# A change to a kernel

A Trainium2 kernel in raw Bass. Each change is traced through the code before it is run; then its result is given, and at the end why.

## The inputs

From the reference program:

~~~python
kernel_name = 'mk_audio_tower_d1_tok_audfeat256_r4_9af0e5'
~~~

The reference program's inputs, by name, type and shape:

~~~text
x: float32 [128, 125, 64]
L0_tok_w: float32 [5, 1, 64]
L0_tok_b: float32 [64]
L0_tok_gamma: float32 [64]
L0_tok_beta: float32 [64]
L0_tok_alpha: float32 [64]
L0_attn_A_log: float32 [16]
L0_attn_D_param: float32 [64]
L0_attn_scale: float32 [64]
L0_attn_W_dt: float32 [64, 64]
L0_attn_b_dt: float32 [64]
L0_attn_W_B: float32 [16, 64]
L0_attn_b_B: float32 [16]
L0_attn_W_C: float32 [16, 64]
L0_attn_b_C: float32 [16]
L0_ffn_Wr: float32 [64, 64]
L0_ffn_br: float32 [64]
L0_ffn_W1: float32 [64, 64, 128]
L0_ffn_b1: float32 [64, 128]
L0_ffn_W2: float32 [64, 128, 64]
L0_ffn_b2: float32 [64, 64]
~~~

## The kernel

This version passes the check below. Parts that the changes do not touch are left out, as marked.

~~~python
from contextlib import ExitStack
import concourse.bass as bass
from concourse import mybir
F32 = mybir.dt.float32
I32 = mybir.dt.int32
U32 = mybir.dt.uint32
U8 = mybir.dt.uint8
ALU = mybir.AluOpType
ACT = mybir.ActivationFunctionType
ET = mybir.EngineType
AX_X = mybir.AxisListType.X
P = 128
T_IN = 125
C = 64
TAPS = 5
L = 63
GL = 7
NG = L // GL
CHUNKS = 3
GPC = NG // CHUNKS
CL = GL * GPC
NGP = NG - 2
SL = 16
NSL = -(-L // SL)
PL = 8
NPL = -(-L // PL)
PUT = 3
PN = 2
N = 16
S = L + 1
DC = 16
NDC = C // DC
U = DC * S
BANK = 512
E = 64
HID = 128
TOK = P * L
ROW = 68
HALVES = ((0, 32), (32, L))
PAIRS = (2 * 32 + E) // 2
UNIT = 4
UNITS = -(-PAIRS // UNIT)
UROWS = 2 * UNIT * P
QG = 8
NQ = -(-L // QG)
QH = 4
PARTS = ((0, 8), (8, 24), (24, 32), (32, L))
QN = 3
EPS_GN = 0.001
EPS_LN = 1e-05
DT_MIN = 1e-19
DT_RESTART = 1e18
NPROJ = C + 2 * N
H_CR, HCP_CR, ADD_CR, G_CR, H2_CR = 4, 2, 2, 1, 1
RING = 4
XRING = 8
WRING = XRING + 15
YRING = 4
STEPS = -(-PAIRS // 2)
WROW = HID + C + 1
BLOCK = 4 * P * WROW
OUT = 3 * C
CQ = -(-L // 8)
IDS = 32
def slab(n):
    return slice(SL * n, min(SL * (n + 1), L))
def pairs_of(i):
    h, d = divmod(i, STEPS)
    return range(h * PAIRS + 2 * d, h * PAIRS + min(2 * d + 2, PAIRS))
def step_of(n):
    return n // PAIRS * STEPS + n % PAIRS // 2
def eight(g):
    return slice(PL * g, min(PL * (g + 1), L))
def span_of(g):
    return slice(QG * g, min(QG * (g + 1), L))
def part_of(g):
    return [QG * g < z for a, z in PARTS].index(True)
def groups_of(h):
    return range(QH * h, min(QH * (h + 1), NQ))
def unit_of(n):
    return (n // PAIRS) * UNITS + (n % PAIRS) // UNIT
def pool_upto(k):
    return k + 1 - dve_upto(k)
class Chain:
    def __init__(self, eng, sem, at=0):
        self.eng, self.sem, self.at = eng, sem, at
    def link(self, ins):
        ins.then_inc(self.sem, 1)
        self.at = self.at + 1
        self.eng.wait_ge(self.sem, self.at)
def build(nc, x, w, b, gamma, beta, alpha, A_log, D_param, scale, W_dt, b_dt, W_B, b_B, W_C, b_C,
          Wr, br, W1, b1, W2, b2, out):
    sorted_rows = [nc.dram_tensor(f"sorted_rows{k}", (UNITS * UROWS, C), F32, kind="Internal").ap() for k in range(2)]
    expert_out = [nc.dram_tensor(f"expert_out{k}", (UNITS * UROWS, C), F32, kind="Internal").ap() for k in range(2)]
    packed = nc.dram_tensor("packed", (E, P, WROW), F32, kind="Internal").ap()
    with ExitStack() as ctx:
        def sb(name, shape, dt=F32):
            return ctx.enter_context(nc.sbuf_tensor(name, shape, dt))
        def sem(name):
            return ctx.enter_context(nc.semaphore(name))
        XPAIRS = L + 2
        x_w1 = sb("x_w1", [P, XPAIRS * P])
        hg = sb("hg", [P, L, C])
        xp1 = sb("xp1", [P, L, ROW])
        dt_t = sb("dt_t", [P, C * S])
        xt = sb("xt", [P, XPAIRS * P])
        us_lg = sb("us_lg", [P, C * S])
        bc = sb("bc", [P, 2 * N, S])
        w_ring = sb("w_ring", [P, 4, U])
        hh_ring = sb("hh_ring", [P, 5, U])
        ident = sb("ident", [P, P])
        ident2 = sb("ident2", [P, C])
        ones = sb("ones", [P, P])
# ... lines 114 to 120 left out
        br_b = sb("br_b", [P, E])
        vecs = sb("vecs", [P, 6, C])
        a_log = sb("a_log", [P, N])
        a_exp = sb("a_exp", [P, 4, N])
        eps = sb("eps", [P, 3])
        stats = sb("stats", [P, NG, 6])
        gn = sb("gn", [P, 5])
        pad_rows = sb("pad_rows", [P, 2 * UNIT * C])
        mx = sb("mx", [P, L, 8])
# ... lines 130 to 145 left out
        b2w = sb("b2w", [P, P])
        uT = xt[0:C + 1, 0:3 * GL * P].rearrange("p (k n) -> p k n", k=3)
        dt = dt_t[:, :]
        up = xt[:, C * S:2 * C * S]
        us3 = us_lg[:, :].rearrange("p (d s) -> p d s", s=S)
        logits = us_lg[:, 0:L * E].rearrange("p (l e) -> p l e", e=E)
        hh_flat = hh_ring[:, :, :].rearrange("p k n -> p (k n)")
        wtap = hh_ring[:, 4, BANK:BANK + TAPS * C].rearrange("p (k d) -> p k d", d=C)
        ctmp = hh_ring[:, 4, 0:GL * C].rearrange("p (l d) -> p l d", d=C)
        gtmp = hh_flat[:, 0:2 * SL * C].rearrange("p (k l d) -> p k l d", k=2, d=C)
        h_gamma = xt[:, 0:L * C].rearrange("p (l d) -> p l d", d=C)
        xn_flat = xp1[:, :, :].rearrange("p l r -> p (l r)")
        xn = xn_flat[:, 0:(L + 1) * C].rearrange("p (l d) -> p l d", d=C)
        uP = x_w1[:, 0:PUT * PL // 2 * P].rearrange("p (k n) -> p k n", k=PUT)
        def runs(v, h):
            n = HALVES[h][1] - HALVES[h][0]
            return [v[:, E * n * c:E * n * (c + 1)].rearrange("p (e l) -> p e l", e=E) for c in range(2)]
        mask = [runs(hh_flat, 0), runs(xt[:, C * S:2 * C * S], 1)]
        w_flat = w_ring[:, :, :].rearrange("p k n -> p (k n)")
        tmp = w_flat
        tmp3 = tmp.rearrange("p (d s) -> p d s", s=S)
        dt3 = dt.rearrange("p (d s) -> p d s", s=S)
        rank = [runs(w_flat, 0), runs(xt, 1)]
        nT = xt[:, 0:3 * BANK].rearrange("p (k n) -> p k n", k=3)
        comb = [v.rearrange("p (l e) -> p l e", e=E) for v in (us_lg[:, 0:(L + 1) * E], hh_flat[:, 0:(L + 1) * E])]
        cT = w_flat[:, 0:2 * BANK].rearrange("p (k n) -> p k n", k=2)
        o = XRING * 2 * WROW
        w_places = [v[:, 2 * WROW * k:2 * WROW * (k + 1)].rearrange("p (t n) -> p t n", t=2)
                    for v, count in ((x_w1, XRING), (dt_t, 10), (bc[:, :, :].rearrange("p n s -> p (n s)"), 5))
                    for k in range(count)]
        rows_in = x_w1[:, o:o + RING * UNIT * P].rearrange("p (k q n) -> p k q n", k=RING, n=P)
        o += RING * UNIT * P
        xT_e = x_w1[:, o:o + 4 * P].rearrange("p (k q n) -> p k q n", k=2, n=P)
        o += 4 * P
        hT_e = x_w1[:, o:o + 8 * P].rearrange("p (k t q n) -> p k t q n", k=2, t=2, n=P)
        o += 8 * P
        y_e = x_w1[:, o:o + YRING * 4 * C].rearrange("p (k q t d) -> p k q t d", k=YRING, q=2, d=C)
        y1 = xt[:, 0:L * C].rearrange("p (l d) -> p l d", d=C)
        y2 = xt[:, L * C:2 * L * C].rearrange("p (l d) -> p l d", d=C)
        ps = ctx.enter_context(nc.psum_tensor("ps", [P, 8, BANK], F32))
        def banks(a, n):
            return ps[:, a:a + n, :].rearrange("p k n -> p (k n)")
        s_x = [sem(f"s_x{g}") for g in range(NG)]
        s_settled = sem("s_settled")
        s_xready = sem("s_xready")
        s_vecs = sem("s_vecs")
        s_wcol = sem("s_wcol")
# ... lines 193 to 200 left out
        s_wconv = sem("s_wconv")
        s_xT = sem("s_xT")
        s_xTc = sem("s_xTc")
        s_conv = sem("s_conv")
        s_y = sem("s_y")
        s_yq = sem("s_yq")
        s_wtap = sem("s_wtap")
        s_wT = sem("s_wT")
        s_wcat = sem("s_wcat")
        s_dve = sem("s_dve")
# ... lines 211 to 274 left out
        s_st = [sem(f"s_st{k}") for k in range(YRING)]
        s_yl = [[sem(f"s_yl{k}_{g}") for g in range(NQ)] for k in range(2)]
        s_comb = sem("s_comb")
        s_cT = sem("s_cT")
        s_cTc = sem("s_cTc")
        s_cb = sem("s_cb")
        s_cbc = sem("s_cbc")
        s_b2 = sem("s_b2")
        s_fin = sem("s_fin")
        s_out = sem("s_out")
        def h_buf(k):
            return hh_ring[:, k % 2, :].rearrange("p (d s) -> p d s", s=S)
        def hc_buf(k):
            return hh_ring[:, 2 + k % 2, :].rearrange("p (d s) -> p d s", s=S)
        def w_of(n):
            return w_places[n % WRING]
        def load_rows(eng, n):
            h, u = divmod(n, UNITS)
            eng.dma_start(rows_in[:, n % RING].rearrange("p q n -> p (q n)"),
                          sorted_rows[h][u * UROWS:(u + 1) * UROWS, :].rearrange("(p t) r -> p (t r)", t=2 * UNIT)
                          ).then_inc(s_rows[n % RING], 16)
        def settle(eng):
            eng.sem_inc(s_settled, 1)
        def experts(engine, g):
            return nc.values_load_multi_w_load_instructions(te[0:1, bass.ds(g, IDS)], engines=[engine],
                                                            min_val=0, max_val=(E - 1) * BLOCK,
                                                            skip_runtime_bounds_check_because="te is a count of experts, "
                                                            "clamped to E - 1, times the bytes of a block")[1]
        block = ctx.enter_context(nc.Block())
        @block.sync
        def _(sp):
            flat = x.rearrange("b t c -> b (t c)")
            cut = [0] + [min((2 * GL * (g + 1) + 2), T_IN) for g in range(NG - 1)] + [T_IN]
            sp.dma_start(wcol[0:C, 0:1], w[4, 0, :].rearrange("(c a) -> c a", a=1)).then_inc(s_wcol, 16)
            for g in range(NG):
                a, z = cut[g] * C, cut[g + 1] * C
                sp.dma_start(x_w1[:, P + a:P + z], flat[:, a:z]).then_inc(s_x[g], 16)
            for v in range(2):
                half = slice(v * C, (v + 1) * C)
                sp.dma_start(wst[0:C, half], W_dt).then_inc(s_wproj, 16)
                sp.dma_start(wst[C:C + N, half], W_B).then_inc(s_wproj, 16)
                sp.dma_start(wst[C + N:NPROJ, half], W_C).then_inc(s_wproj, 16)
            for g in range(NG):
                sp.wait_ge(s_x[g], 16)
                sp.sem_inc(s_xready, 1)
            sp.wait_ge(s_pool, 5)
            for k in range(2):
# ... lines 322 to 336 left out
            def load_weights(h, q, es):
                n = h * PAIRS + q
                if n >= WRING:
                    sp.wait_ge(s_yb, step_of(n - WRING) + 1)
                for t in range(2):
                    sp.dma_start(w_of(n)[:, t, :].bitcast(U8),
                                 blocks[bass.ds(es[t], BLOCK)].rearrange("(p n) -> p n", p=P)
                                 ).then_inc(s_win[n % WRING], 16)
            sp.wait_ge(s_pack, 16 * 4)
            sp.wait_ge(s_xT, NGP)
            for n in range(2 * PAIRS):
                h, q = n // PAIRS, n % PAIRS
# ... lines 349 to 366 left out
        def _(pool):
            ch = Chain(pool, s_pool)
            ch.link(pool.memset(ident[:, :], 0.0))
            ch.link(pool.memset(ident2[:, :], 0.0))
            pool.affine_select(out=ident[:, :], in_=ident[:, :], compare_op=ALU.not_equal, fill=1.0, base=0,
                               pattern=[[-1, P]], channel_multiplier=1).then_inc(s_ident, 1)
            for s in range(2):
# ... lines 374 to 377 left out
            ch.link(pool.memset(tri[:, :], 1.0))
            ch.link(pool.affine_select(out=tri[:, :], in_=tri[:, :], compare_op=ALU.is_gt, fill=0.0, base=0,
                                       pattern=[[1, P]], channel_multiplier=-1))
            pool.iota(iota_e_i[:, :], [[1, E]], base=0, channel_multiplier=0).then_inc(s_consts, 1)
            pool.iota(tile_no_i[:, :], [[P, 1]], base=0, channel_multiplier=1).then_inc(s_consts, 1)
            pool.memset(us3[:, :, 0:1], 0.0).then_inc(s_consts, 1)
            blocks = x_w1[:, :].rearrange("p (m h d) -> p m h d", h=2, d=C)
            def conv_here(g):
                a = GL * g
                y = hg[:, a:a + GL, :]
                for k in range(TAPS):
                    m = a + k // 2
                    out = y if k == 0 else ctmp
                    ch.link(pool.tensor_tensor(out, blocks[:, m:m + GL, k % 2, :],
                                               wtap[:, k:k + 1, :].broadcast_to([P, GL, C]), ALU.mult))
                    if k > 0:
                        ch.link(pool.tensor_tensor(y, y, ctmp, ALU.add))
                pool.wait_ge(s_vecs, 16 * 6)
                pool.tensor_tensor(y, y, vecs[:, 0:1, :].broadcast_to([P, GL, C]), ALU.add).then_inc(s_yq, 1)
            def by_gamma(g):
                span = slice(GL * g, GL * (g + 1))
                if g < NGP:
                    pool.wait_ge(s_y, g + 1)
                else:
                    pool.wait_ge(s_yq, g + 1 - NGP)
                pool.tensor_tensor(h_gamma[:, span, :], hg[:, span, :], vecs[:, 1:2, :].broadcast_to([P, GL, C]), ALU.mult
                                   ).then_inc(s_hgamma, 1)
            pool.wait_ge(s_wtap, 16)
            pool.wait_ge(s_zero, 4)
            pool.wait_ge(s_xready, NG)
            for g in range(NGP, NG):
                conv_here(g)
            for g in range(5):
                by_gamma(g)
            def rest(n):
                m = slab(n)
                pool.wait_ge(s_neg, n + 1)
                pool.tensor_tensor(hg[:, m, :], hg[:, m, :], gtmp[:, n % 2, 0:m.stop - m.start, :], ALU.add
                                   ).then_inc(s_hn, 1)
            def normalise(g):
                m = slice(eight(g).stop - PN, eight(g).stop)
                scale, shift = (lsm[:, i, m].unsqueeze(2).broadcast_to([P, PN, C]) for i in (5, 6))
                pool.wait_ge(s_nm, PL * g // SL + 1)
                ch.link(pool.tensor_tensor(xn[:, m, :], hg[:, m, :], scale, ALU.mult))
                pool.tensor_tensor(xn[:, m, :], xn[:, m, :], shift, ALU.add).then_inc(s_lnq, 1)
            def scaled(n):
                m = slab(n)
                pool.wait_ge(s_ln, min(2 * n + 2, NPL))
                pool.wait_ge(s_lnq, min(2 * n + 2, NPL))
                pool.tensor_tensor(us3[:, :, 1 + m.start:1 + m.stop], xn[:, m, :].rearrange("p l d -> p d l"),
                                   vecs[:, 5, :].unsqueeze(2).broadcast_to([P, C, m.stop - m.start]), ALU.mult
                                   ).then_inc(s_us, 1)
            rest(0)
# ... lines 431 to 447 left out
            def make_w(c, k):
                if k == 0:
                    pool.wait_ge(s_up, c + 1)
                pool.wait_ge(s_h, c * N + k + 1)
                settle(pool)
                pool.tensor_tensor(w_ring[:, k % 4, :].rearrange("p (d s) -> p d s", s=S),
                                   up3[:, bass.ds(c * DC, DC), :],
                                   bc[:, k:k + 1, :].broadcast_to([P, DC, S]), ALU.mult).then_inc(s_w, 1)
            def chunk(c, last):
                for k in range(N):
                    if k + 2 < N:
                        make_w(c, k + 2)
                    elif not last:
                        make_w(c + 1, k + 2 - N)
                    if not (last and k == N - 1):
                        pool.wait_ge(s_h, c * N + k + 1 + H_CR)
                        pool.wait_ge(s_add, c * (N + 1) + k + ADD_CR)
                        pool.tensor_tensor(hc_buf(k), h_buf(k),
                                           bc[:, N + k:N + k + 1, :].broadcast_to([P, DC, S]),
                                           ALU.mult).then_inc(s_hcp, 1)
# ... lines 468 to 476 left out
            def normalise2(g):
                m = slice(span_of(g).stop - QN, span_of(g).stop)
                scale, shift = (lsm[:, i, m].unsqueeze(2).broadcast_to([P, QN, C]) for i in (5, 6))
                pool.wait_ge(s_nmr, part_of(g) + 1)
                ch.link(pool.tensor_tensor(xn[:, m, :], hg[:, m, :], scale, ALU.mult))
                pool.tensor_tensor(xn[:, m, :], xn[:, m, :], shift, ALU.add).then_inc(s_ln2q, 1)
            def add_bias(g):
                v = logits[:, span_of(g), :]
                pool.wait_ge(s_lgr, g + 1)
                pool.tensor_tensor(v, v, br_b[:, :].unsqueeze(1).broadcast_to([P, v.shape[1], E]), ALU.add
                                   ).then_inc(s_lgc, 1)
# ... lines 488 to 495 left out
            for h, (a, z) in enumerate(HALVES):
                for c in range(2):
                    for l in range(a, z):
                        if c == 0 and l == a:
                            pool.wait_ge(s_slot, 3 * h + 1)
                        if c == 0 and l == a + QG:
                            pool.wait_ge(s_slot, 3 * h + 2)
                        if c == 1 and l == a:
                            pool.wait_ge(s_slot, 3 * h + 3)
                        pool.indirect_dma_start(
                            out=sorted_rows[h], out_offset=bass.IndirectOffsetOnAxis(ap=slot_i[:, c, l:l + 1], axis=0),
                            in_=xn[:, l, :], in_offset=None).then_inc(s_disp[h], 16)
            for h in range(2):
                for j in range(YRING):
                    pool.wait_ge(s_st[j], 16 * (((h + 1) * STEPS + YRING - 1 - j) // YRING))
                for g in groups_of(h):
                    for c, y in enumerate((y1, y2)):
                        for l in range(span_of(g).start, span_of(g).stop):
                            pool.indirect_dma_start(
                                out=y[:, l, :], out_offset=None, in_=expert_out[h],
                                in_offset=bass.IndirectOffsetOnAxis(ap=slot_i[:, c, l:l + 1], axis=0)
                            ).then_inc(s_yl[c][g], 16)
        @block.tensor
        def _(pe):
            def x_transposes(g, k):
                pe.wait_ge(s_xready, g + 1 + (g + 1 == NGP))
                t = banks(2 * k, 2)
                for j in range(GL + (g + 1 == NGP)):
                    last = pe.transpose(t[:, j * P:(j + 1) * P],
                                        x_w1[:, (GL * g + 1 + j) * P:(GL * g + 2 + j) * P], ident[:, :])
                last.then_inc(s_xT, 1)
            def conv(g, k):
                o = ps[:, 6 + k, :]
                for j in range(GL + 2):
                    lo, hi = max(j - 2, 0), min(j, GL - 1)
                    m = lo - (j - 2)
                    last = pe.matmul(o[:, lo * C:(hi + 1) * C], xt[:, (GL * g + j) * P:(GL * g + j + 1) * P],
                                     wconv[:, m:m + hi - lo + 1, :],
                                     start=(j == 0), stop=(j == GL + 1), skip_group_check=True)
                last.then_inc(s_conv, 1)
            pe.wait_ge(s_ident, 1)
            pe.wait_ge(s_zero, 4)
            x_transposes(0, 0)
            x_transposes(1, 1)
            pe.wait_ge(s_wconv, 3)
            for g in range(NGP):
                k = g % GPC
                if g < NGP - 2:
                    if g > 0:
                        pe.wait_ge(s_xTc, g)
                    x_transposes(g + 2, (k + 2) % 3)
                pe.wait_ge(s_xTc, min(g + 2, NGP))
                if g > 1:
                    pe.wait_ge(s_y, g - 1)
                conv(g, g % 2)
            pe.wait_ge(s_wproj, 16 * 6)
            pe.transpose(ps[:, 0, 0:NPROJ], wst[:, :], ident[0:NPROJ, 0:NPROJ]).then_inc(s_wT, 1)
            pe.wait_ge(s_wcat, 2)
            pe.wait_ge(s_zero, 6)
            pe.wait_ge(s_y, NGP)
            def project(g):
                pe.wait_ge(s_uTc, g + 1)
                if g >= 2:
                    pe.wait_ge(s_projc, g - 1)
                for j in range(PL // 2):
                    a = NPROJ * 2 * (j % 2)
                    last = pe.matmul(ps[:, 4 + 2 * (g % 2) + j // 2, a:a + 2 * NPROJ], uP[:, g % PUT, j * P:(j + 1) * P],
                                     wcat[:, :], start=True, stop=True)
                last.then_inc(s_proj, 1)
            for g in range(NPL):
                pe.wait_ge(s_ln, g + 1)
                pe.wait_ge(s_lnq, g + 1)
                if g >= 2:
                    pe.wait_ge(s_uTc, g - 1)
                for j in range(PL // 2):
                    a = (PL * g + 2 * j) * C
                    last = pe.transpose(ps[:, g % 2, j * P:(j + 1) * P], xn_flat[:, a:a + P], ident[:, :])
                last.then_inc(s_uT, 1)
                if g > 0:
# ... lines 575 to 577 left out
            def ssm_sums(c, last):
                pe.wait_ge(s_h2, c + H2_CR)
                half = DC // 2
                for k in range(-1, N):
# ... lines 582 to 588 left out
                    for i in range(2):
                        ins = pe.matmul(ps[:, i, :], ident[:, :], hh_ring[:, buf, i * BANK:(i + 1) * BANK],
                                        start=(k < 0), stop=(k == N - 1), skip_group_check=True)
                    ins.then_inc(s_add, 1)
                    if k < 0:
                        for i in range(2):
                            pe.matmul(ps[:, i, :].rearrange("p (d s) -> p d s", s=S)[:, :, 1:S], ident[:, :],
                                      hg[:, :, bass.ds(c * DC + i * half, half)].rearrange("p l d -> p d l"),
                                      start=False, stop=False, skip_group_check=True)
# ... lines 598 to 602 left out
            def logits_of(g):
                pe.wait_ge(s_uTc, NPL + g + 1)
                if g >= 2:
                    pe.wait_ge(s_lgr, g - 1)
                for j in range(QG // 2):
                    last = pe.matmul(ps[:, 4 + g % 2, j * P:(j + 1) * P], nT[:, g % 3, j * P:(j + 1) * P], wr[:, :],
                                     start=True, stop=True)
                last.then_inc(s_lg, 1)
            def transposes_of(g):
                pe.wait_ge(s_ln2, g + 1)
                pe.wait_ge(s_ln2q, min(g + 1, QH))
                if g >= 2:
                    pe.wait_ge(s_uTc, NPL + g - 1)
                for j in range(QG // 2):
                    l = QG * g + 2 * j
                    last = pe.transpose(ps[:, g % 2, j * P:(j + 1) * P], xn[:, l:l + 2, :].rearrange("p l d -> p (l d)"),
                                        ident[:, :])
                last.then_inc(s_uT, 1)
            def totals_of(h):
                pe.wait_ge(s_uTc, NPL + groups_of(h).stop)
                for c in range(2):
                    pe.wait_ge(s_cnt, 2 * h + c + 1)
                    one = pe.matmul(ps[:, 0, 0:E], ones[:, :], seg[:, 0, c, :], start=(c == 0), stop=(c == 1))
                    two = pe.matmul(ps[:, 1, 0:E], tri[:, :], seg[:, 0, c, :], start=(c == 0), stop=(c == 1))
                one.then_inc(s_tot, 1)
                two.then_inc(s_tot, 1)
                pe.wait_ge(s_te, h + 1)
                pe.transpose(ps[0:1, 2, 0:P], tile_e[:, h:h + 1], ident[:, :]).then_inc(s_teT, 1)
            for h in range(2):
                for g in groups_of(h):
# ... lines 633 to 642 left out
            def rows_T(i):
                for j, n in enumerate(pairs_of(i)):
                    u = unit_of(n)
                    if n % PAIRS % UNIT == 0:
                        pe.wait_ge(s_rows[u % RING], 16 * (u // RING + 1))
                    last = pe.transpose(ps[:, i % 2, j * P:(j + 1) * P], rows_in[:, u % RING, n % PAIRS % UNIT, :],
                                        ident[:, :])
                last.then_inc(s_rT, 1)
            def hidden(i):
                for n in pairs_of(i):
                    pe.wait_ge(s_win[n % WRING], 32 * (n // WRING + 1))
                pe.wait_ge(s_rTc, i + 1)
                for j, n in enumerate(pairs_of(i)):
                    for t in range(2):
                        last = pe.matmul(ps[:, 2 + 2 * (i % 2) + t, j * P:(j + 1) * P],
                                         w_of(n)[t * C:(t + 1) * C, t, 0:HID],
                                         xT_e[t * C:(t + 1) * C, i % 2, j, :], start=True, stop=True)
                last.then_inc(s_hid, 1)
            def outputs(i):
                pe.wait_ge(s_reluA, i + 1)
                pe.wait_ge(s_reluB, i + 1)
                if i >= 1:
                    pe.wait_ge(s_yb, i)
                for j, n in enumerate(pairs_of(i)):
                    for t in range(2):
                        last = pe.matmul(ps[:, 6 + j, t * OUT:(t + 1) * OUT], hT_e[:, i % 2, t, j, :],
                                         w_of(n)[:, t, 0:OUT], start=True, stop=True)
                last.then_inc(s_yps, 1)
# ... lines 671 to 681 left out
            def bias_of(q):
                pe.wait_ge(s_cTc, q + 1)
                if q >= 2:
                    pe.wait_ge(s_cbc, q - 1)
                for j in range(4):
                    last = pe.matmul(ps[:, 4 + q % 2, j * P:(j + 1) * P], cT[:, q % 2, j * P:(j + 1) * P], b2w[:, :],
                                     start=True, stop=True)
                last.then_inc(s_cb, 1)
            for q in range(CQ):
# ... lines 691 to 693 left out
                for j in range(4):
                    last = pe.transpose(ps[:, q % 2, j * P:(j + 1) * P],
                                        comb[0][:, 8 * q + 2 * j:8 * q + 2 * j + 2, :].rearrange("p l e -> p (l e)"), ident[:, :])
                last.then_inc(s_cT, 1)
                if q > 0:
                    bias_of(q - 1)
            bias_of(CQ - 1)
        @block.scalar
        def _(act):
            act.dma_start(wcol[C:P, 1:2], w[3, 0, :].rearrange("(c a) -> c a", a=1)).then_inc(s_wcol, 16)
            act.dma_start(wcol[0:C, 1:2], w[2, 0, :].rearrange("(c a) -> c a", a=1)).then_inc(s_wcol, 16)
            act.dma_start(wcol[C:P, 2:3], w[1, 0, :].rearrange("(c a) -> c a", a=1)).then_inc(s_wcol, 16)
            act.dma_start(wcol[0:C, 2:3], w[0, 0, :].rearrange("(c a) -> c a", a=1)).then_inc(s_wcol, 16)
            act.dma_start(wtap.rearrange("p k d -> p (k d)"), w.rearrange("k a c -> a (k c)").broadcast_to([P, TAPS * C])
                          ).then_inc(s_wtap, 16)
            for i, v in enumerate((b, gamma, beta, alpha, D_param, scale)):
                act.dma_start(vecs[:, i, :], v.rearrange("(a c) -> a c", a=1).broadcast_to([P, C])
                              ).then_inc(s_vecs, 16)
            for i, (v, a) in enumerate(((b_dt, 0), (b_B, C), (b_C, C + N))):
                act.dma_start(b_proj[:, a:a + (C, N, N)[i]], v.rearrange("(a c) -> a c", a=1).broadcast_to([P, (C, N, N)[i]])
                              ).then_inc(s_bproj, 16)
            act.dma_start(a_log[:, :], A_log.rearrange("(a c) -> a c", a=1).broadcast_to([P, N])
                          ).then_inc(s_aexp, 16)
            for g in range(NGP):
                n = GL + (g + 1 == NGP)
                act.wait_ge(s_xT, g + 1)
                act.activation(xt[:, (GL * g + 1) * P:(GL * g + 1 + n) * P], banks(2 * (g % 3), 2)[:, 0:n * P],
                               ACT.Copy).then_inc(s_xTc, 1)
            act.wait_ge(s_wT, 1)
            act.wait_ge(s_zero, 5)
            for v in range(2):
                half = slice(v * C, (v + 1) * C)
                act.activation(wcat[half, v * NPROJ:(v + 1) * NPROJ], ps[half, 0, 0:NPROJ], ACT.Copy).then_inc(s_wcat, 1)
            act.wait_ge(s_gnvar, 1)
            act.activation(gn[:, 2:3], gn[:, 1:2], ACT.Sqrt, bias=eps[:, 0:1]).then_inc(s_gnsd, 1)
            def deviation(n):
                act.wait_ge(s_var, n + 1)
                act.activation(lsm[:, 4, slab(n)], lsm[:, 3, slab(n)], ACT.Sqrt, scale=1.0 / C, bias=eps[:, 1:2]
                               ).then_inc(s_sd, 1)
            def normalise(g):
                act.wait_ge(s_nm, PL * g // SL + 1)
                for l in range(PL * g, eight(g).stop - PN):
                    last = act.activation(xn[:, l, :], hg[:, l, :], ACT.Identity, scale=lsm[:, 5, l:l + 1],
                                          bias=lsm[:, 6, l:l + 1])
                last.then_inc(s_ln, 1)
            def uP_copy(g):
                act.wait_ge(s_uT, g + 1)
                if g >= PUT:
                    act.wait_ge(s_proj, g - PUT + 1)
                act.activation(uP[:, g % PUT, :], ps[:, g % 2, :], ACT.Copy).then_inc(s_uTc, 1)
            deviation(0)
            normalise(0)
            normalise(1)
            for g in range(2, NPL):
                uP_copy(g - 2)
                for n in range(1, NSL):
                    if g == min(2 * n, NPL - 3):
                        deviation(n)
                normalise(g)
# ... lines 753 to 765 left out
            parts = [[v[:, c * U:(c + 1) * U] for v in (tmp, dt)] for c in range(NDC)]
            r0 = [banks(6 - 2 * c, 2) for c in range(NDC)]
            for (t, d), r in zip(parts, r0):
                act.activation(r, t, ACT.Ln, bias=eps[:, 2:3]).then_inc(s_lnp, 1)
# ... lines 770 to 777 left out
            def sum_out(c):
                act.wait_ge(s_add, (c + 1) * (N + 1) + ADD_CR)
                settle(act)
                act.activation(hg[:, :, bass.ds(c * DC, DC)].rearrange("p l d -> p d l"),
                               banks(0, 2).rearrange("p (d s) -> p d s", s=S)[:, :, 1:S], ACT.Copy
                               ).then_inc(s_h2, 1)
            def skip(c, j):
                d = c * DC + j
                act.activation(hh_ring[:, 4, j * S:(j + 1) * S], us3[:, d, :], ACT.Copy, scale=vecs[:, 4, d:d + 1]
                               ).then_inc(s_skip, 1)
            act.wait_ge(s_us, NSL)
            for j in range(DC):
                skip(0, j)
            def exps(c, behind):
                for k in range(N):
# ... lines 793 to 796 left out
                    settle(act)
                    act.activation(banks(6, 2), d, ACT.Tanh, scale=a_exp[:, 2, k:k + 1]).then_inc(s_th, 1)
                    act.wait_ge(s_h, c * N + k - 1 + H_CR)
                    if c == 0 and k == 0:
                        act.wait_ge(s_up, 3)
                    settle(act)
                    act.activation(banks(2 + 2 * (k % 2), 2), d, ACT.Exp, scale=a_exp[:, 1, k:k + 1]
                                   ).then_inc(s_dA, 1)
                    if k == 2 and behind:
# ... lines 806 to 814 left out
            for a, z in PARTS:
                act.activation(hg[:, a:z, (NDC - 1) * DC:C].rearrange("p l d -> p d l"),
                               banks(0, 2).rearrange("p (d s) -> p d s", s=S)[:, :, 1 + a:1 + z], ACT.Copy
                               ).then_inc(s_h2, 1)
            def std(c):
                span = slice(*PARTS[c])
                act.wait_ge(s_stat, c + 1)
                act.activation(lsm[:, 4, span], lsm[:, 3, span], ACT.Sqrt, scale=1.0 / C, bias=eps[:, 1:2]
                               ).then_inc(s_std, 1)
            def norm(g):
                act.wait_ge(s_nmr, part_of(g) + 1)
                for l in range(QG * g, span_of(g).stop - (QN if g < QH else 0)):
                    last = act.activation(xn[:, l, :], hg[:, l, :], ACT.Identity, scale=lsm[:, 5, l:l + 1],
                                          bias=lsm[:, 6, l:l + 1])
                last.then_inc(s_ln2, 1)
            def nT_copy(g):
                act.wait_ge(s_uT, NPL + g + 1)
                if g >= 3:
                    act.wait_ge(s_lg, g - 2)
                act.activation(nT[:, g % 3, :], ps[:, g % 2, :], ACT.Copy).then_inc(s_uTc, 1)
            def logits_copy(g):
                n = span_of(g).stop - QG * g
                act.wait_ge(s_lg, g + 1)
                act.activation(logits[:, span_of(g), :], ps[:, 4 + g % 2, 0:n * E].rearrange("p (l e) -> p l e", e=E),
                               ACT.Copy).then_inc(s_lgr, 1)
            std(0)
            norm(0)
# ... lines 842 to 862 left out
            def xT_copy(i):
                m = len(pairs_of(i))
                act.wait_ge(s_rT, i + 1)
                act.activation(xT_e[:, i % 2, 0:m, :].rearrange("p q n -> p (q n)"), ps[:, i % 2, 0:m * P], ACT.Copy
                               ).then_inc(s_rTc, 1)
            def relu_A(i):
                act.wait_ge(s_hid, i + 1)
                if i >= 2:
                    act.wait_ge(s_yps, i - 1)
                for j, n in enumerate(pairs_of(i)):
                    last = act.activation(hT_e[:, i % 2, 0, j, :], ps[:, 2 + 2 * (i % 2), j * P:(j + 1) * P], ACT.Relu,
                                          bias=w_of(n)[:, 0, HID + C:WROW])
                last.then_inc(s_reluA, 1)
            def store(i):
                q, m = pairs_of(i)[0] % PAIRS, len(pairs_of(i))
                act.wait_ge(s_yb, i + 1)
                rows = expert_out[i // STEPS].rearrange("(u p t) d -> u p t d", p=P, t=2 * UNIT)
                act.dma_start(rows[q // UNIT, :, 2 * (q % UNIT):2 * (q % UNIT) + 2 * m, :],
                              y_e[:, i % YRING, 0:m].rearrange("p q t d -> p (q t) d")).then_inc(s_st[i % YRING], 16)
            def next_rows(i):
                n = (i + 1) // (UNIT // 2) - 1 + RING
                if (i + 1) % (UNIT // 2) == 0 and n < 2 * UNITS and n % UNITS >= RING:
                    load_rows(act, n)
# ... lines 886 to 898 left out
            for q in range(CQ):
                act.wait_ge(s_cT, q + 1)
                if q >= 2:
                    act.wait_ge(s_cb, q - 1)
                act.activation(cT[:, q % 2, :], ps[:, q % 2, :], ACT.Copy).then_inc(s_cTc, 1)
        @block.vector
        def _(dve):
            ch = Chain(dve, s_dve)
            dve.memset(x_w1[:, 0:P], 0.0).then_inc(s_zero, 1)
            dve.memset(xt[:, 0:P], 0.0).then_inc(s_zero, 1)
            dve.memset(xt[:, (L + 1) * P:(L + 2) * P], 0.0).then_inc(s_zero, 1)
            dve.memset(x_w1[:, P + T_IN * C:(L + 2) * P], 0.0).then_inc(s_zero, 1)
            dve.memset(wcat[:, :], 0.0).then_inc(s_zero, 1)
            dve.memset(wr[:, :], 0.0).then_inc(s_zero, 1)
            dve.memset(b2w[:, :], 0.0).then_inc(s_zero, 1)
            for s, n in ((s_h, H_CR), (s_hcp, HCP_CR), (s_g, G_CR), (s_h2, H2_CR),
                         (s_add, ADD_CR)):
                dve.sem_inc(s, n)
            dve.memset(wcol[C:P, 0:1], 0.0).then_inc(s_dve, 1)
            dve.memset(eps[:, 0:1], EPS_GN).then_inc(s_dve, 1)
            dve.memset(eps[:, 1:2], EPS_LN).then_inc(s_dve, 1)
            dve.memset(eps[:, 2:3], 1.0).then_inc(s_dve, 1)
            dve.memset(dt.rearrange("p (d s) -> p d s", s=S)[:, :, 0:1], DT_RESTART).then_inc(s_dve, 1)
            dve.memset(bc[:, :, 0:1], 0.0).then_inc(s_dve, 1)
            ch.at = 6
            ch.link(dve.memset(xn[:, L, :], 0.0))
            ch.link(dve.memset(tmp3[:, :, 0:1], 0.0))
            dve.wait_ge(s_wcol, 16 * 5)
            dve.wait_ge(s_pool, 4)
            for m in range(3):
                dve.tensor_scalar(wconv[:, m, :], ident2[:, :], wcol[:, m:m + 1], None, ALU.mult
                                  ).then_inc(s_wconv, 1)
            dve.wait_ge(s_vecs, 16 * 6)
            for g in list(range(NGP - 1)) + list(range(NGP, NG)) + [NGP - 1]:
                y = hg[:, GL * g:GL * (g + 1), :]
                if g < NGP:
                    dve.wait_ge(s_conv, g + 1)
                    dve.tensor_tensor(y, ps[:, 6 + g % 2, 0:GL * C].rearrange("p (l d) -> p l d", d=C),
                                      vecs[:, 0:1, :].broadcast_to([P, GL, C]), ALU.add).then_inc(s_y, 1)
                    dve.wait_ge(s_y, g + 1)
                else:
                    dve.wait_ge(s_yq, g + 1 - NGP)
                dve.bn_stats(stats[:, g, :], y.rearrange("p l d -> p (l d)")).then_inc(s_dve, 1)
            ch.at = 8 + NG
            dve.wait_ge(s_dve, ch.at)
            dve.bn_aggr(gn[:, 0:2], stats[:, :, :].rearrange("p g s -> p (g s)")).then_inc(s_gnvar, 1)
            dve.wait_ge(s_gnsd, 1)
            ch.link(dve.reciprocal(gn[:, 3:4], gn[:, 2:3]))
            odd, both = (ps[:, 3, 2 * i * L:2 * (i + 1) * L].rearrange("p (l i) -> p l i", i=2) for i in range(2))
            diff = ps[:, 3, 4 * L:5 * L]
            neg_v, alpha_1 = ps[:, 2:3, 0:C], ps[:, 2:3, C:2 * C]
            dve.tensor_scalar(ps[:, 2, C:2 * C], vecs[:, 3, :], -1.0, None, ALU.add).then_inc(s_dve, 1)
            ch.at = ch.at + 1
            ch.link(dve.tensor_tensor(gn[:, 4:5], gn[:, 0:1], gn[:, 3:4], ALU.mult))
            ch.link(dve.scalar_tensor_tensor(out=ps[:, 2, 0:C], in0=vecs[:, 1, :], scalar=gn[:, 4:5], in1=vecs[:, 2, :],
                                             op0=ALU.mult, op1=ALU.subtract))
            def group_norm(n):
                m, w = slab(n), slab(n).stop - slab(n).start
                h, t = hg[:, m, :], gtmp[:, n % 2, 0:w, :]
                dve.wait_ge(s_hgamma, -(-m.stop // GL))
                ch.link(dve.scalar_tensor_tensor(out=h, in0=h_gamma[:, m, :], scalar=gn[:, 3:4],
                                                 in1=neg_v.broadcast_to([P, w, C]), op0=ALU.mult, op1=ALU.subtract))
                if n >= 2:
                    dve.wait_ge(s_hn, n - 1)
                dve.scalar_tensor_tensor(out=t, in0=h, scalar=0.0, in1=alpha_1.broadcast_to([P, w, C]),
                                         op0=ALU.min, op1=ALU.mult).then_inc(s_neg, 1)
            def statistics(n):
                m = slab(n)
                dve.wait_ge(s_hn, n + 1)
                for l in range(m.start, m.stop):
                    dve.bn_stats(lstat[:, l, :], hg[:, l, :]).then_inc(s_dve, 1)
                ch.at = ch.at + m.stop - m.start
                dve.wait_ge(s_dve, ch.at)
                ch.link(dve.tensor_copy(odd[:, m, :], lstat[:, m, 4:6]))
                dve.tensor_tensor(both[:, m, :], lstat[:, m, 1:3], odd[:, m, :], ALU.add).then_inc(s_dve, 1)
                dve.tensor_tensor(lsm[:, 1, m], lstat[:, m, 1], odd[:, m, 0], ALU.subtract).then_inc(s_dve, 1)
# ... lines 975 to 980 left out
            def factors(n):
                m = slab(n)
                dve.wait_ge(s_sd, n + 1)
                ch.link(dve.reciprocal(lsm[:, 5, m], lsm[:, 4, m]))
                dve.scalar_tensor_tensor(out=lsm[:, 6, m], in0=both[:, m, 0], scalar=-0.5, in1=lsm[:, 5, m],
                                         op0=ALU.mult, op1=ALU.mult).then_inc(s_nm, 1)
# ... lines 987 to 1003 left out
            def magnitudes(n):
                m = slab(n)
                dve.wait_ge(s_dve, ch.at)
                cols = slice(1 + m.start, 1 + m.stop)
                dve.tensor_scalar(tmp3[:, :, cols].bitcast(U32), dt3[:, :, cols].bitcast(U32), 1, 1,
                                  ALU.logical_shift_left, ALU.logical_shift_right).then_inc(s_abs, 1)
# ... lines 1010 to 1025 left out
            dve.wait_ge(s_acols, 1)
            dve.tensor_scalar(a_exp[:, 1, :], a_exp[:, 0, :], -1.0, None, ALU.mult).then_inc(s_acols, 1)
            dve.tensor_scalar(a_exp[:, 2, :], a_exp[:, 0, :], -0.5, None, ALU.mult).then_inc(s_acols, 1)
            dve.reciprocal(a_exp[:, 3, :], a_exp[:, 0, :]).then_inc(s_acols, 1)
            dve.wait_ge(s_acols, 4)
# ... lines 1031 to 1034 left out
            for c, (t, d, v, u) in enumerate(parts):
                dve.wait_ge(s_lnp, c + 1)
                dve.scalar_tensor_tensor(out=d, in0=d, scalar=DT_MIN, in1=banks(6 - 2 * c, 2), op0=ALU.max, op1=ALU.add
                                         ).then_inc(s_dt, 1)
            dve.wait_ge(s_dt, NDC)
            for c, (t, d, v, u) in enumerate(parts):
                r = banks(6 - 2 * c, 2)
                dve.wait_ge(s_r0, c + 1)
                ch.link(dve.tensor_tensor(t, d, r, ALU.mult))
                ch.link(dve.scalar_tensor_tensor(out=r, in0=t, scalar=-2.0, in1=r, op0=ALU.add, op1=ALU.mult))
                dve.tensor_tensor(v, r, u, ALU.mult).then_inc(s_up, 1)
            def times_tanh(i, k):
                wv = w_ring[:, k % 4, :]
                dve.wait_ge(s_w, i + 1)
                dve.wait_ge(s_th, i + 1)
                dve.tensor_tensor(wv, banks(6, 2), wv, ALU.mult).then_inc(s_g, 1)
            def times_c(c, k):
                dve.wait_ge(s_h, c * N + k + 1 + H_CR)
                dve.wait_ge(s_add, c * (N + 1) + k + ADD_CR)
                dve.tensor_tensor(hc_buf(k), h_buf(k), bc[:, N + k:N + k + 1, :].broadcast_to([P, DC, S]),
                                  ALU.mult).then_inc(s_hcv, 1)
            def ssm_chunk(c, last):
                for k in range(N):
                    i = c * N + k
                    wv = w_ring[:, k % 4, :]
                    dA = banks(2 + 2 * (k % 2), 2)
                    dve.wait_ge(s_dA, i + 1)
                    dve.wait_ge(s_g, i + 1 + G_CR)
# ... lines 1063 to 1095 left out
            def scales_of(c):
                span = slice(*PARTS[c])
                dve.wait_ge(s_std, c + 1)
                ch.link(dve.reciprocal(lsm[:, 5, span], lsm[:, 4, span]))
                dve.scalar_tensor_tensor(out=lsm[:, 6, span], in0=lsm[:, 0, span], scalar=-0.5, in1=lsm[:, 5, span],
                                         op0=ALU.mult, op1=ALU.mult).then_inc(s_nmr, 1)
# ... lines 1102 to 1162 left out
            def place(h):
                dve.wait_ge(s_tot, 2 * h + 2)
                ch.link(dve.tensor_scalar(small_i[:, :], ps[:, 0, 0:E], float(P - 1), None, ALU.add))
                ch.link(dve.tensor_scalar(small_i[:, :], small_i[:, :], P.bit_length() - 1, None,
                                          ALU.logical_shift_right))
                ch.link(dve.tensor_copy(tiles, small_i[:, :]))
# ... lines 1169 to 1176 left out
                for c in range(2):
                    for g in groups_of(h):
# ... lines 1179 to 1188 left out
                        elif g == groups_of(h)[-1]:
                            rows_of(c, a + QG if c == 0 else a, v.stop)
                ch.link(dve.tensor_scalar(under, ends, tile_no[:, 0:1], None, ALU.is_le))
                dve.tensor_reduce(tile_e[:, h:h + 1], under, AX_X, ALU.add).then_inc(s_te, 1)
                dve.wait_ge(s_teT, h + 1)
                dve.tensor_scalar(te[:, h * P:(h + 1) * P], ps[0:1, 2, 0:P], float(E - 1), float(BLOCK), ALU.min, ALU.mult
                                  ).then_inc(s_tei, 1)
                dve.wait_ge(s_slot, 3 * (h + 1))
# ... lines 1197 to 1211 left out
            dve.wait_ge(s_eexp, 1)
            ch.link(dve.tensor_scalar(top[:, 4, :], top[:, 1, :], 1.0, None, ALU.add))
            ch.link(dve.reciprocal(top[:, 5, :], top[:, 4, :]))
            ch.link(dve.tensor_tensor(gate2[:, :], top[:, 1, :], top[:, 5, :], ALU.mult))
            def relu_B(i):
                dve.wait_ge(s_hid, i + 1)
                for j, n in enumerate(pairs_of(i)):
                    last = dve.tensor_scalar(hT_e[:, i % 2, 1, j, :], ps[:, 3 + 2 * (i % 2), j * P:(j + 1) * P],
                                             w_of(n)[:, 1, HID + C:WROW], 0.0, ALU.add, ALU.max)
                last.then_inc(s_reluB, 1)
            def y_copy(i):
                m = len(pairs_of(i))
                if i >= YRING:
                    dve.wait_ge(s_st[i % YRING], 16 * (i // YRING))
                dve.wait_ge(s_yps, i + 1)
                dve.tensor_copy(y_e[:, i % YRING, 0:m],
                                ps[:, 6:6 + m, 0:2 * OUT].rearrange("p q (t d) -> p q t d", d=OUT)[:, :, :, OUT - C:OUT]
                                ).then_inc(s_yb, 1)
# ... lines 1230 to 1248 left out
            def gate_rows(k, g):
                span = span_of(g)
                n = span.stop - span.start
                y = (y1, y2)[k]
                dve.wait_ge(s_yl[k][g], 16 * n)
                ch.link(dve.tensor_tensor(y[:, span, :], y[:, span, :],
                                          gates[k][:, span].unsqueeze(2).broadcast_to([P, n, C]), ALU.mult))
                return dve.tensor_tensor(hg[:, span, :], hg[:, span, :], y[:, span, :], ALU.add)
            for q in range(CQ):
                n = min(8, L - 8 * q)
# ... lines 1259 to 1265 left out
_INS = ["x", "L0_tok_w", "L0_tok_b", "L0_tok_gamma", "L0_tok_beta", "L0_tok_alpha", "L0_attn_A_log",
# ... lines 1267 to 1269 left out
def kernel(**inputs):
# ... lines 1271 to 1276 left out
    for name in _INS:
        a = _np.ascontiguousarray(inputs[name])
        arrays[f"in_{name}"] = a
        args.append(nc.dram_tensor(f"in_{name}", a.shape, _mybir.dt.from_np(a.dtype), kind="ExternalInput").ap())
    args.append(nc.dram_tensor("out_dram", (P, L, C), F32, kind="ExternalOutput").ap())
# ... lines 1282 to 1285 left out
~~~

## The check

Each version is built for the chip and then run in the instruction-level simulator with its race detector on. The run must end, and the outputs must be finite and agree with the reference within bounds. A version can fail by a data race, a semaphore race, a deadlock, NaN or inf, wrong values, a read of memory that it has not written, or a refusal by the build. The simulator fills memory that was never written with NaN and refuses most reads of bytes that still belong to an earlier tile.

## Change 1, to the kernel above

~~~diff
--- before.py
+++ after.py
@@ -19,7 +19,8 @@
 CHUNKS = 3
 GPC = NG // CHUNKS
 CL = GL * GPC
-NGP = NG - 2
+NGQ = 2
+NGP = NG - NGQ
 SL = 16
 NSL = -(-L // SL)
 PL = 8
@@ -293,6 +294,9 @@
             eng.dma_start(rows_in[:, n % RING].rearrange("p q n -> p (q n)"),
                           sorted_rows[h][u * UROWS:(u + 1) * UROWS, :].rearrange("(p t) r -> p (t r)", t=2 * UNIT)
                           ).then_inc(s_rows[n % RING], 16)
+        def first_block(i):
+            a = GL * (i + NGQ) + (i > 0)
+            return a, GL * (i + NGQ + 1) + 1 - a
         def settle(eng):
             eng.sem_inc(s_settled, 1)
         def experts(engine, g):
@@ -396,16 +400,16 @@
                 pool.tensor_tensor(y, y, vecs[:, 0:1, :].broadcast_to([P, GL, C]), ALU.add).then_inc(s_yq, 1)
             def by_gamma(g):
                 span = slice(GL * g, GL * (g + 1))
-                if g < NGP:
-                    pool.wait_ge(s_y, g + 1)
+                if g < NGQ:
+                    pool.wait_ge(s_yq, g + 1)
                 else:
-                    pool.wait_ge(s_yq, g + 1 - NGP)
+                    pool.wait_ge(s_y, g + 1 - NGQ)
                 pool.tensor_tensor(h_gamma[:, span, :], hg[:, span, :], vecs[:, 1:2, :].broadcast_to([P, GL, C]), ALU.mult
                                    ).then_inc(s_hgamma, 1)
             pool.wait_ge(s_wtap, 16)
             pool.wait_ge(s_zero, 4)
-            pool.wait_ge(s_xready, NG)
-            for g in range(NGP, NG):
+            pool.wait_ge(s_xready, NGQ + 1)
+            for g in range(NGQ):
                 conv_here(g)
             for g in range(5):
                 by_gamma(g)
@@ -517,15 +521,16 @@
                             ).then_inc(s_yl[c][g], 16)
         @block.tensor
         def _(pe):
-            def x_transposes(g, k):
-                pe.wait_ge(s_xready, g + 1 + (g + 1 == NGP))
-                t = banks(2 * k, 2)
-                for j in range(GL + (g + 1 == NGP)):
-                    last = pe.transpose(t[:, j * P:(j + 1) * P],
-                                        x_w1[:, (GL * g + 1 + j) * P:(GL * g + 2 + j) * P], ident[:, :])
+            def x_transposes(i):
+                a, n = first_block(i)
+                pe.wait_ge(s_xready, i + NGQ + 1)
+                t = banks(2 * (i % 3), 2)
+                for j in range(n):
+                    last = pe.transpose(t[:, j * P:(j + 1) * P], x_w1[:, (a + j) * P:(a + j + 1) * P], ident[:, :])
                 last.then_inc(s_xT, 1)
-            def conv(g, k):
-                o = ps[:, 6 + k, :]
+            def conv(i):
+                g = i + NGQ
+                o = ps[:, 6 + i % 2, :]
                 for j in range(GL + 2):
                     lo, hi = max(j - 2, 0), min(j, GL - 1)
                     m = lo - (j - 2)
@@ -535,19 +540,18 @@
                 last.then_inc(s_conv, 1)
             pe.wait_ge(s_ident, 1)
             pe.wait_ge(s_zero, 4)
-            x_transposes(0, 0)
-            x_transposes(1, 1)
+            x_transposes(0)
+            x_transposes(1)
             pe.wait_ge(s_wconv, 3)
-            for g in range(NGP):
-                k = g % GPC
-                if g < NGP - 2:
-                    if g > 0:
-                        pe.wait_ge(s_xTc, g)
-                    x_transposes(g + 2, (k + 2) % 3)
-                pe.wait_ge(s_xTc, min(g + 2, NGP))
-                if g > 1:
-                    pe.wait_ge(s_y, g - 1)
-                conv(g, g % 2)
+            for i in range(NGP):
+                if i + 2 < NGP:
+                    if i > 0:
+                        pe.wait_ge(s_xTc, i)
+                    x_transposes(i + 2)
+                pe.wait_ge(s_xTc, min(i + 2, NGP))
+                if i > 1:
+                    pe.wait_ge(s_y, i - 1)
+                conv(i)
             pe.wait_ge(s_wproj, 16 * 6)
             pe.transpose(ps[:, 0, 0:NPROJ], wst[:, :], ident[0:NPROJ, 0:NPROJ]).then_inc(s_wT, 1)
             pe.wait_ge(s_wcat, 2)
@@ -714,11 +718,10 @@
                               ).then_inc(s_bproj, 16)
             act.dma_start(a_log[:, :], A_log.rearrange("(a c) -> a c", a=1).broadcast_to([P, N])
                           ).then_inc(s_aexp, 16)
-            for g in range(NGP):
-                n = GL + (g + 1 == NGP)
-                act.wait_ge(s_xT, g + 1)
-                act.activation(xt[:, (GL * g + 1) * P:(GL * g + 1 + n) * P], banks(2 * (g % 3), 2)[:, 0:n * P],
-                               ACT.Copy).then_inc(s_xTc, 1)
+            for i in range(NGP):
+                a, n = first_block(i)
+                act.wait_ge(s_xT, i + 1)
+                act.activation(xt[:, a * P:(a + n) * P], banks(2 * (i % 3), 2)[:, 0:n * P], ACT.Copy).then_inc(s_xTc, 1)
             act.wait_ge(s_wT, 1)
             act.wait_ge(s_zero, 5)
             for v in range(2):
@@ -929,17 +932,22 @@
                 dve.tensor_scalar(wconv[:, m, :], ident2[:, :], wcol[:, m:m + 1], None, ALU.mult
                                   ).then_inc(s_wconv, 1)
             dve.wait_ge(s_vecs, 16 * 6)
-            for g in list(range(NGP - 1)) + list(range(NGP, NG)) + [NGP - 1]:
+            for g in (2, 3, 4, 0, 5, 6, 7, 1, 8):
+                if g == 7:
+                    dve.wait_ge(s_xTc, 5)
+                    dve.tensor_copy(ps[:, 2, 2 * C:3 * C], vecs[:, 2, :]).then_inc(s_dve, 1)
+                    dve.tensor_scalar(ps[:, 2, C:2 * C], vecs[:, 3, :], -1.0, None, ALU.add).then_inc(s_dve, 1)
                 y = hg[:, GL * g:GL * (g + 1), :]
-                if g < NGP:
-                    dve.wait_ge(s_conv, g + 1)
-                    dve.tensor_tensor(y, ps[:, 6 + g % 2, 0:GL * C].rearrange("p (l d) -> p l d", d=C),
+                if g >= NGQ:
+                    i = g - NGQ
+                    dve.wait_ge(s_conv, i + 1)
+                    dve.tensor_tensor(y, ps[:, 6 + i % 2, 0:GL * C].rearrange("p (l d) -> p l d", d=C),
                                       vecs[:, 0:1, :].broadcast_to([P, GL, C]), ALU.add).then_inc(s_y, 1)
-                    dve.wait_ge(s_y, g + 1)
+                    dve.wait_ge(s_y, i + 1)
                 else:
-                    dve.wait_ge(s_yq, g + 1 - NGP)
+                    dve.wait_ge(s_yq, g + 1)
                 dve.bn_stats(stats[:, g, :], y.rearrange("p l d -> p (l d)")).then_inc(s_dve, 1)
-            ch.at = 8 + NG
+            ch.at = 10 + NG
             dve.wait_ge(s_dve, ch.at)
             dve.bn_aggr(gn[:, 0:2], stats[:, :, :].rearrange("p g s -> p (g s)")).then_inc(s_gnvar, 1)
             dve.wait_ge(s_gnsd, 1)
@@ -947,10 +955,8 @@
             odd, both = (ps[:, 3, 2 * i * L:2 * (i + 1) * L].rearrange("p (l i) -> p l i", i=2) for i in range(2))
             diff = ps[:, 3, 4 * L:5 * L]
             neg_v, alpha_1 = ps[:, 2:3, 0:C], ps[:, 2:3, C:2 * C]
-            dve.tensor_scalar(ps[:, 2, C:2 * C], vecs[:, 3, :], -1.0, None, ALU.add).then_inc(s_dve, 1)
-            ch.at = ch.at + 1
             ch.link(dve.tensor_tensor(gn[:, 4:5], gn[:, 0:1], gn[:, 3:4], ALU.mult))
-            ch.link(dve.scalar_tensor_tensor(out=ps[:, 2, 0:C], in0=vecs[:, 1, :], scalar=gn[:, 4:5], in1=vecs[:, 2, :],
+            ch.link(dve.scalar_tensor_tensor(out=ps[:, 2, 0:C], in0=vecs[:, 1, :], scalar=gn[:, 4:5], in1=ps[:, 2, 2 * C:3 * C],
                                              op0=ALU.mult, op1=ALU.subtract))
             def group_norm(n):
                 m, w = slab(n), slab(n).stop - slab(n).start
~~~

### Trace

1. Hunks in the diff's order.
   - Constants: `NGQ = 2`, and `NGP = NG - NGQ` is still 7.
   - `first_block(i)` gives the first block and block count of each transposed run.
   - Pool: `by_gamma` swaps its `s_y`/`s_yq` branches. The `s_xready` wait drops from 9 to 3. `conv_here` runs on groups 0 and 1 instead of 7 and 8.
   - PE: `x_transposes(i)`, `conv(i)` and their loop now mean group i+2. They touch `x_w1`, `xt`, banks 0-5 and 6-7.
   - ACT: the copy into `xt` uses `first_block`.
   - DVE: group order is (2,3,4,0,5,6,7,1,8). Two early writes go to bank 2 behind `s_xTc` 5, and `ch.at` becomes 10 + NG.
   - DVE: the later alpha write and its `ch.at + 1` go, and `in1` becomes `ps[:, 2, 2 * C:3 * C]`.

2. Do the transposes cover what `conv` reads? For i=0, a=14 and n=22-14=8, blocks 14..21. For i=1, a=22 and n=7, blocks 22..28. For i=3, a=36 and n=7, blocks 36..42. For i=6, a=57 and n=64-57=7, blocks 57..63. The runs tile 14..63 with no gap. `conv(0)` reads 14..22 and `conv(6)` reads 56..64. Block 64 is `xt[:, (L+1)*P:(L+2)*P]`, zeroed by DVE, and PE waits `s_zero` 4. Eight blocks are 1024 columns, exactly two banks.

3. Does `conv(i)` wait long enough? It reads up to block 7i+22. The copies done at `s_xTc >= i+2` reach block 7(i+4) = 7i+28. For i=5 and 6 the wait is 7, meaning all copies. That closes through `pe.wait_ge(s_xTc, min(i + 2, NGP))`.

4. Is x loaded when PE transposes it? The cuts are 0, 16, 30, 44, ..., 114, 125. Run i ends with block 7(i+3), whose last time is 14(i+3)-1. Chunks 0..i+2 cover times below 14(i+3)+2, and the wait is i+3. For i=0 that is time 41 against 44. For i=6 the wait is 9, all chunks. Time 125 is zero from the fourth memset, covered by `s_zero` 4.

5. Is x loaded when Pool reads it? `conv_here(1)` has a=7 and k=4: m=9, blocks 9..15, even half, time 28. Three chunks give times below 44. Block 0 is zeroed by the first DVE memset, and `pool.wait_ge(s_zero, 4)` orders it. SP alone raises `s_xready`, in order, so a value of 3 has one meaning. The DMAs still in flight write columns from time 44 on, disjoint from the reads.

6. PSUM rotation of the transposes. `x_transposes(i+2)` reuses the banks of i-1: at i=1, run 3 takes banks 0-1 of run 0, and `s_xTc >= 1` has that copy done. At i=4, run 6 takes banks 0-1 of run 3 with `s_xTc >= 4`. At i=0, banks 4-5 are fresh. `conv(i)` uses bank 6 + i%2; i=2 waits `s_y` 1, and i=6 waits 5, where DVE has consumed i=4. DVE takes i as 0,1,2,3,4,5,6, matching the counts.

7. `h_gamma` aliases `xt` columns 0..4032: could `by_gamma` overwrite blocks PE still needs? Group g writes columns 448g..448(g+1). Groups 0 and 1 end at 896, while live blocks start at column 1792. Group 3 ends exactly at 1792. Group 4 writes 1792..2240 after `s_y` 3, with convs 0..2 finished; conv 3 starts at block 35. Group 8 ends at column 4032 and waits `s_y` 7. The DVE memset of `xt[:, 0:P]` precedes group 0's write through `s_zero` 4. The calls for groups 5..8 are left out, but the function's own wait covers each.

8. `uP` occupies `x_w1` columns 0..1536, which Pool now reads in blocks 0..15. Can ACT write there early? `uP_copy(0)` needs `s_uT`, which needs `s_lnq` 1. Pool raises that in `normalise`, after `conv_here`, whose multiplies are each waited by `ch.link`. Ordered.

9. Weight places also cover `x_w1` columns 0..3088, and the printed SP wait is only `s_xT` 7, which does not cover Pool. The source address `es` comes from `te`, written by DVE in `place` after routing, so after every conv. The loop lines between are left out. The dependence on `te` puts the loads after the normalisation and Pool's reads.

10. Can DVE write bank 2 before `g == 7`'s conv? Banks 2-3 belong to runs i=1 and i=4, and the last ACT read there raises `s_xTc` to 5. Runs 5 and 6 use banks 4-5 and 0-1. So `dve.wait_ge(s_xTc, 5)` clears bank 2 of both PE and ACT, and no engine collides there. The wait is met without this DVE position: run 4 is issued at loop i=2, which asks only for `s_y` 0 or 1 by then.

11. Does the new DVE order hang? g=0 waits `s_yq` 1 and g=1 waits 2. Pool issues both `conv_here` calls before any `by_gamma`, and they need only `s_wtap`, `s_zero`, `s_xready` 3, `s_vecs` and its own chain. None depends on a later DVE step.

12. Counts on `s_dve`: 6 early increments, 2 links, 9 `bn_stats`, 2 new writes make 19 = 10 + 9. The reciprocal takes it to 20, then 21 and 22. The old code ended at 21, one lower. Printed later waits use `ch.at`, so they follow. No printed line on another engine waits on `s_dve`.

13. Are the new operands legal and written? The beta copy is fp32 from `vecs` after `s_vecs` 96, to a PSUM column range 128..192. The negation has `in0` in SBUF and `in1` in PSUM, one PSUM tensor input, which the Trainium skill's PSUM page permits; writes are 4-byte. The wait for 19 completes both bank 2 writes before `bn_aggr`. The same-engine read-after-write hazard described by the Trainium skill's Vector page is therefore closed. `alpha_1` is read in `group_norm` much later.

14. `hg` and statistics: Pool writes groups 0 and 1, DVE writes 2..8, and `stats[:, g, :]` is filled for all nine. `group_norm(0)` waits `s_hgamma` 3, and `bn_aggr` came after every `bn_stats`. The arithmetic of each group is unchanged in kind; only the engine per group moves.

15. Weighing: no fault was found in coverage, counts, banks or aliasing. The riskiest new access is the early DVE write of bank 2 during the conv phase, closed by `dve.wait_ge(s_xTc, 5)`. Next is the `h_gamma` overwrite of `xt`, closed by `pool.wait_ge(s_y, g + 1 - NGQ)`. What remains is an absolute `s_dve` count in left-out lines. The forecast is that the version passes.

Verdict before the run: it passes the check (chance of passing: 89 in 100).

### Result

The version passed the check. It also gave the right result on a Trainium2 chip.

## Why change 1 passed

A near version failed with a data race:

~~~text
PsumBankConflict: PSUM bank conflict (core 0): PE WRITE(ps) and the earlier DVE WRITE(ps) both use PSUM bank 6, partitions 0-31, and nothing orders them: the earlier instruction is DVE instruction #19 and engine PE is only synchronized with DVE instructions through #18.
Prior Instruction I-5237 : DVE TensorCopy wait:S[s_vecs]>=96 out=[dt.float32@ps_set+3520:[[4096, 128], [1, 64]]] in=[dt.float32@vecs_set+128:[[384, 128], [1, 64]]]  update:S[s_dve]++1
[cut]
~~~

From that version to this one:

~~~diff
--- before.py
+++ after.py
@@ -933,8 +933,9 @@
                                   ).then_inc(s_wconv, 1)
             dve.wait_ge(s_vecs, 16 * 6)
-            beta_p, alpha_p = ps[:, 6, BANK - C:BANK], ps[:, 7, BANK - C:BANK]
-            dve.tensor_copy(beta_p, vecs[:, 2, :]).then_inc(s_dve, 1)
-            dve.tensor_scalar(alpha_p, vecs[:, 3, :], -1.0, None, ALU.add).then_inc(s_dve, 1)
             for g in (2, 3, 4, 0, 5, 6, 7, 1, 8):
+                if g == 7:
+                    dve.wait_ge(s_xTc, 5)
+                    dve.tensor_copy(ps[:, 2, 2 * C:3 * C], vecs[:, 2, :]).then_inc(s_dve, 1)
+                    dve.tensor_scalar(ps[:, 2, C:2 * C], vecs[:, 3, :], -1.0, None, ALU.add).then_inc(s_dve, 1)
                 y = hg[:, GL * g:GL * (g + 1), :]
                 if g >= NGQ:
@@ -954,7 +955,7 @@
             odd, both = (ps[:, 3, 2 * i * L:2 * (i + 1) * L].rearrange("p (l i) -> p l i", i=2) for i in range(2))
             diff = ps[:, 3, 4 * L:5 * L]
-            neg_v, alpha_1 = ps[:, 2:3, 0:C], ps[:, 7:8, BANK - C:BANK]
+            neg_v, alpha_1 = ps[:, 2:3, 0:C], ps[:, 2:3, C:2 * C]
             ch.link(dve.tensor_tensor(gn[:, 4:5], gn[:, 0:1], gn[:, 3:4], ALU.mult))
-            ch.link(dve.scalar_tensor_tensor(out=ps[:, 2, 0:C], in0=vecs[:, 1, :], scalar=gn[:, 4:5], in1=beta_p,
+            ch.link(dve.scalar_tensor_tensor(out=ps[:, 2, 0:C], in0=vecs[:, 1, :], scalar=gn[:, 4:5], in1=ps[:, 2, 2 * C:3 * C],
                                              op0=ALU.mult, op1=ALU.subtract))
             def group_norm(n):
~~~

The fragile place is the early beta and alpha writes, which share PSUM with the PE's convolution phase. In the near version, `beta_p` was `ps[:, 6, BANK - C:BANK]`, written before the group loop. The message's offset 3520 is 6·512 + 448, and its output is that `tensor_copy`.

The PE was synchronized only through DVE #18. Counting the printed DVE instructions makes #18 the third `wconv` write, covered by `pe.wait_ge(s_wconv, 3)`. The copy is #19. The PE instruction is not named. It is likely a matmul of `conv(0)`, which uses bank 6 and has no `s_y` wait. Its columns 0..447 miss the copy's 448..511, but the PSUM skill page's rule is per bank and quadrant, not per address.

This version writes bank 2 at `g == 7`. Transpose runs 1 and 4 used that bank, and `dve.wait_ge(s_xTc, 5)` follows ACT's copy of run 4. Runs 5 and 6 use banks 4-5 and 0-1. The position protects as well: DVE has already passed `s_conv` 5, and `conv(4)` follows the PE's wait for `s_xTc` 6.

The trace in hindsight. Step 10 decided it: bank 2's last transpose user is run 4, released by `s_xTc` 5. One detail there is loose: loop i=2 "asks only for `s_y` 0 or 1 by then". `x_transposes(4)` comes before that loop's `s_y` 1 wait, which is the PE's first, so run 4 itself asks for none. Step 10 also missed that the earlier `s_conv` 5 wait already implies `s_xTc` 6.

The block tiling, cuts, `s_dve` 19 and then 22, and the 1536 and 3088 columns all recount correctly. Step 9 rested partly on the left-out loading loop and `place`. Step 12 left open absolute `s_dve` counts in left-out lines. The check and the chip run show no fault from either.

To carry over. When a DVE write is moved into a PSUM bank during PE work, list every PE and ACT use of that whole bank before and after it, and find the wait that orders each. Disjoint columns do not help.
